# A change to a kernel

A Trainium2 kernel in raw Bass. Each change is traced through the code before it is run; then its result is given, and at the end why.

## The inputs

The reference program's inputs, by name, type and shape:

~~~text
L0_attn_u: float32 [1, 1024, 256]
L0_attn_in_proj_w: float32 [1288, 256]
L0_attn_out_proj_w: float32 [256, 512]
L0_attn_D: float32 [8]
L0_attn_dt_bias: float32 [8]
L0_attn_A_log: float32 [8]
L0_attn_bnorm_w: float32 [128]
L0_attn_cnorm_w: float32 [128]
L0_attn_ln_w: float32 [256]
L0_attn_ln_b: float32 [256]
L0_ffn_gate_w: float32 [64, 256]
L0_ffn_wg: float32 [64, 256, 96]
L0_ffn_wu: float32 [64, 256, 96]
L0_ffn_wd: float32 [64, 96, 256]
L0_c: float32 [1, 256]
L0_wmod: float32 [256, 1536]
L1_attn_wq_comp: float32 [256, 64]
L1_attn_wq_up: float32 [64, 2048]
L1_attn_wk: float32 [256, 128]
L1_attn_wv: float32 [256, 128]
L1_attn_q_norm_w: float32 [128]
L1_attn_k_norm_w: float32 [128]
L1_attn_sink_logit: float32 [16]
L1_attn_out_w1: float32 [4, 512, 256]
L1_attn_out_w2: float32 [1024, 256]
L1_ffn_gate_W_packed: int32 [2048, 128]
L1_ffn_gate_scales: float32 [2048, 8]
L1_ffn_up_W_packed: int32 [2048, 128]
L1_ffn_up_scales: float32 [2048, 8]
L1_ffn_down_W_packed: int32 [256, 1024]
L1_ffn_down_scales: float32 [256, 64]
L1_c: float32 [1, 256]
L1_wmod: float32 [256, 1536]
~~~

## The kernel

This version passes the check below. Parts that the changes do not touch are left out, as marked.

~~~python
import numpy as np
import concourse.bass as bass
from concourse import mybir
from contextlib import ExitStack
ARENA = 53100
def adaln_two_layers(nc, x_in, w_in, w_out, gate_w, wgu, wd, wmod, ccol, cols, rows, sinks, rope, consts,
                     wqc, wqup, wkv, w1, w2, gpk, upk, dpk, gsc, usc, dsc, out):
    f32, bf16, i16, i32, u32, f16 = (mybir.dt.float32, mybir.dt.bfloat16, mybir.dt.int16, mybir.dt.int32,
                                     mybir.dt.uint32, mybir.dt.float16)
    ALU = mybir.AluOpType
    ACT = mybir.ActivationFunctionType
    AX = mybir.AxisListType.X
    P = 128
    T = x_in.shape[0] // P
    DM = x_in.shape[1]
    KC = DM // P
    DI, H, HD, N = 512, 8, 64, 128
# ... lines 18 to 23 left out
    with ctx:
        def sem(name):
            return ctx.enter_context(nc.semaphore(name))
        with nc.sbuf_tensor("arena", [P, ARENA], f32) as arena:
            pass
        bank = [ctx.enter_context(nc.psum_tensor(f"bank{i}", [P, 512], f32)) for i in range(8)]
        def at(offset, *dims, parts=P):
            n = int(np.prod(dims))
            assert offset + n <= ARENA, (offset, dims)
            v = arena[0:parts, offset:offset + n]
            if len(dims) == 2:
                v = v.rearrange("p (a b) -> p a b", b=dims[1])
            elif len(dims) == 3:
                v = v.rearrange("p (a b c) -> p a b c", b=dims[1], c=dims[2])
            return v
# ... lines 39 to 44 left out
        mod = [at(4096, 6, DM), at(5632, 6, DM)]
# ... lines 46 to 69 left out
        A0 = 10560
        uT = at(A0, KC, T * P)
        zx = at(A0 + 2048, T, 2 * DI)
        zs, xs = zx[:, :, 0:DI], zx[:, :, DI:2 * DI]
        bc = at(A0 + 10240, T, 2 * N + H)
        state = at(A0 + 12352, 2, DI)
        w_in_s = at(A0 + 13376, KC, w_in.shape[2])
        w_out_s = at(A0 + 15952, 4, DM)
        cT = at(A0 + 16976, T, P)
        bT = at(A0 + 18000, T, P)
        bn = at(A0 + 19024, T, P)
        gate_s = at(A0 + 20048, KC, E)
        un = at(A0 + 20176, T, DM)
        Lm = at(A0 + 22224, 2, H * P)
        yT = at(A0 + 26320, 2, DI)
        un_y, yo_s = at(A0 + 20176, 2, DI), at(A0 + 21200, DI)
        junk = at(A0 + 28368, 2, P)
        dt = [at(A0 + 28624 + 64 * i, T * H) for i in range(4)]
        wmod_s = at(A0 + 22224, 2, KC, 6 * DM)
        scb = at(A0 + 12352, 4, P)
        A1 = A0 + 28880
        ss = at(A1, T, 2)
        rbc = at(A1 + 16, T * 2)
        dA = at(A1 + 32, T, H)
        ncs, ecs, dec, etot = (at(A1 + 96 + 64 * i, T, H) for i in range(4))
        nA = at(A1 + 352, H)
        zero = at(A1 + 360, 1024)
        gabs = at(A0 + 16976, 4, DM)
        X0 = A1 + 1392
        XB = X0 + 5120
        xD = [at(XB + 512 * t, DI) for t in range(T)]
        xdec = [at(XB + 4096 + 512 * t if t < 5 else A0 + 24272 + 512 * (t - 5), DI) for t in range(T - 1)]
        ld_x_wq, ld_con, ld_mod, ld_mod_rest, ld_small, ld_c_w12, ld_cols_wqup, ld_win, ld_wout, ld_gate = map(
            sem, ["ld_x_wq", "ld_con", "ld_mod", "ld_mod_rest", "ld_small", "ld_c_w12", "ld_cols_wqup", "ld_win", "ld_wout", "ld_gate"])
        zero_set, xin_zeroed = sem("zero_set"), sem("xin_zeroed")
        dve_chain, act_chain, pool_chain = sem("dve_chain"), sem("act_chain"), sem("pool_chain")
# ... lines 106 to 111 stand in the diff
        z_ready, xs_ready, bc_ready = map(sem, ["z_ready", "xs_ready", "bc_ready"])
        dt_abs, dt_log, dA_ready, cs_mm, decs_in, decs_ready = map(
            sem, ["dt_abs", "dt_log", "dA_ready", "cs_mm", "decs_in", "decs_ready"])
        rbc_ready, bcn_ready, bcT_mm, bcT_ready = map(sem, ["rbc_ready", "bcn_ready", "bcT_mm", "bcT_ready"])
        csrow_mm, G_mm, L_ready, M_ready = map(sem, ["csrow_mm", "G_mm", "L_ready", "M_ready"])
        xD_ready, xh_ready, xdec_ready, Yd_mm, Yo_mm, yo_ready, st_mm, state_ready, y_ready = map(
            sem, ["xD_ready", "xh_ready", "xdec_ready", "Yd_mm", "Yo_mm", "yo_ready", "st_mm", "state_ready", "y_ready"])
        yT_mm, yT_ready, o_mm, x1_ready = map(sem, ["yT_mm", "yT_ready", "o_mm", "x1_ready"])
        NS = 13
        PAIR = 4 * KC * FI + 2 * DM
        slot_at = [X0 + PAIR * (i + 1) if i < 3 else A0 + PAIR * (i - 3) if i < 6 else X0 if i == 6 else A0 + PAIR * (i - 4) for i in range(NS)]
        wgu_s = [at(o, 2, 2 * KC * FI) for o in slot_at]
        wd_s = [at(o + 4 * KC * FI, 2, DM, parts=FI) for o in slot_at]
        NX = 4
        xg = [at(XB + 5120 + 512 * i, 2, DM) for i in range(2)] + [at(XB + 512 * i, 2, DM) for i in range(2)]
        xgT = [at(XB + 1024 + 512 * i, 4, P) for i in range(2)]
        sg = [at(XB + 2048 + 256 * i, 2, FI) for i in range(2)]
        hid = [at(XB + 2560 + 256 * i, 2, FI) for i in range(2)]
        hidT = [at(XB + 3072 + 256 * i, 2 * P, parts=FI) for i in range(2)]
        ob = [at(XB + 3584 + 512 * i, 2, DM) for i in range(3)]
        NG = E // 4
        h2T = [at(A0 + 28368 + 256 * i, KC, P) for i in range(2)]
        R0 = A0 + 13376
        prob, slotv, wvalid, eqk = (at(R0 + 512 * i, T, E) for i in range(4))
        rest = at(R0 + 2048, E)
        mask_b, run_b = (at(A0 + 27904 + 256 * i, 256).bitcast(bf16).rearrange("p (a b) -> p a b", b=E) for i in range(2))
        top8 = at(A0 + 27344, T, TOPK)
        rmax, rsum = at(A0 + 27408, T), at(A0 + 27416, T)
# ... lines 140 to 151 left out
        gath = [at(A0 + 2048 * i, TOPK, DM) for i in range(2)]
        tmp2 = at(A0 + 11008, DM)
        B0 = A0 + 11520
# ... lines 155 to 159 left out
        D0 = A0 + 23808
# ... lines 161 to 168 left out
        w12_s = at(A0 + 4096, NH, DM)
        w2_s = at(A0 + 8192, 8, DM)
        wqc_s, wkv_s = at(A0 + 10240, KC, 2 * QD), at(A0 + 10496, KC, 2 * P)
# ... lines 172 to 180 left out
        aT = [at(X0 + 9472, NH, P), at(A0 + 8192, NH, P)]
# ... lines 182 to 204 left out
        places = [(A0 + 2048 * i, "gu_hi") for i in range(4)] + [(A0 + 8192, None)] + [(B0 + 2048 * i, "low") for i in range(6)] + [
# ... lines 206 to 209 left out
        gap = ctx.enter_context(nc.sbuf_tensor("gap", [P, A0], f32))
# ... lines 211 to 220 left out
        gu_hi = [at(A0 + 512 * i, 2, 2, P) for i in range(NT)]
# ... lines 222 to 228 left out
        def _(sp):
# ... lines 230 to 232 left out
            sp.dma_start(wmod_s[:, 0, :, 0:2 * DM], thirds[:, 0, :, 0:2 * DM]).then_inc(ld_mod, 16)
# ... lines 234 to 237 left out
            sp.dma_start(wmod_s[:, 0, :, 2 * DM:], thirds[:, 0, :, 2 * DM:]).then_inc(ld_mod_rest, 16)
            sp.dma_start(wmod_s[:, 1], thirds[:, 1]).then_inc(ld_mod_rest, 16)
# ... lines 240 to 294 left out
            for t in range(T):
                sp.wait_ge(fin_ready, t + 1)
                sp.dma_start(out[t * P:(t + 1) * P, :], x[:, t, :]).then_inc(out_stored, 16)
            sp.wait_ge(out_stored, 16 * T)
        @block.gpsimd
        def _(pool):
            pool.memset(zero, 0.0).then_inc(zero_set, 1)
            for v, value in ((ones, 1.0), (eps5, 1e-5), (eps6, 1e-6), (one_c, 1.0)):
                pool.memset(v, value).then_inc(pool_consts, 1)
            pool.memset(ones_b, 1.0).then_inc(pool_consts, 1)
            pool.wait_ge(ld_con, 16)
            pool.tensor_copy(ident_b, ident).then_inc(pool_consts, 1)
            pool.tensor_copy(strict_b, tri_strict).then_inc(pool_consts, 1)
            for b, m in ((mask_ssd_b, mask_ssd), (mask_first_b, mask_first), (mask_win_b, mask_win)):
                pool.tensor_copy(b.rearrange("p (r c) -> p r c", c=P), under(m, 4)).then_inc(pool_consts, 1)
            def by_head(v):
                return v.rearrange("p (a b) -> p a b", b=HD)
            pool.wait_ge(ld_small, 64)
            for t in range(T):
# ... lines 314 to 319 stand in the diff
            pool.wait_ge(ld_wout, 16)
            pool.tensor_tensor(w_out_s, w_out_s, under(mod[0][:, 2, :], 4), ALU.mult).then_inc(wout_ready, 1)
            pool.wait_ge(un_ready, T)
            for t in range(T):
                pool.tensor_tensor(h[:, t, :], h[:, t, :], mod[0][:, 2, :], ALU.mult).then_inc(pool_chain, 1)
                pool.wait_ge(pool_chain, t + 1)
                pool.tensor_tensor(x[:, t, :], x[:, t, :], h[:, t, :], ALU.add).then_inc(xh_ready, 1)
            pool.wait_ge(xin_zeroed, 16)
            for t in range(T):
                pool.wait_ge(slots_ready, t + 1)
                for k in range(TOPK):
                    pool.indirect_dma_start(xin, bass.IndirectOffsetOnAxis(scatter8[:, t, k:k + 1], 0), h[:, t, :], None,
                                            bounds_check=SLOTS - 1, oob_is_err=False).then_inc(scattered, 16)
            def load_rows(g):
                if g >= NX:
                    pool.wait_ge(xgT_mm, g - NX + 1)
                pool.dma_start(xg[g % NX], xin[4 * CAP * g:4 * CAP * (g + 1), :].rearrange("(q p) c -> p q c", p=P))\
                    .then_inc(xg_loaded[g % NX], 16)
            pool.wait_ge(scattered, 16 * T * TOPK)
# ... lines 339 to 379 left out
            for i in range(NT):
                pool.wait_ge(w_hi_ready, i + 1)
                cols = slice(i * P, (i + 1) * P)
                for a, w in enumerate((wg_s, wu_s)):
                    for j in range(2):
                        pool.tensor_tensor(rounded(w[:, j, cols]), w[:, j, cols], rounded(gu_hi[i][:, a, j]), ALU.subtract)
                pool.tensor_tensor(rounded(wdn_s[:, i, :]), wdn_s[:, i, :], rounded(dn_hi[i]), ALU.subtract).then_inc(w_split, 1)
        @block.scalar
        def _(act):
            chained = [0]
            def link(ins):
                chained[0] += 1
                ins.then_inc(act_chain, 1)
                act.wait_ge(act_chain, chained[0])
            def rsqrt(o, i, scale, eps, done):
                link(act.activation(o, i, ACT.Ln, bias=eps, scale=scale))
                act.activation(o, o, ACT.Exp, scale=-0.5).then_inc(done, 1)
            act.preload_act_table_set("natural_log_exp_and_others")
            act.wait_ge(ld_c_w12, 16)
# ... lines 399 to 405 stand in the diff
            copy_mod(0)
            act.wait_ge(ld_cols_wqup, 16)
            for s in range(T + 2):
                if s < T:
                    act.wait_ge(var_ready, 1 + s + 1)
                    rsqrt(rstd[1][:, s:s + 1], mv[1][:, s, 1:2], 1.0, eps5, rstd_ready)
                if 1 <= s <= T:
                    t = s - 1
                    act.wait_ge(rowsT_mm, t + 1)
                    for j in range(KC):
                        act.activation(uT[:, j, t * P:(t + 1) * P], bank[6 + t % 2][:, j * P:(j + 1) * P], ACT.Identity,
                                       scale=cols_s[:, j:j + 1], bias=cols_s[:, 2 + j:3 + j]).then_inc(rowsT_ready, 1)
                if s >= 2:
                    t = s - 2
                    act.wait_ge(proj_bc, t + 1)
                    if t >= 1:
                        act.wait_ge(bc_ready, t)
                    act.activation(bc[:, t, :], bank[t % 2][:, 0:2 * N + H], ACT.Copy)
                    for j in range(2):
                        ins = act.activation(junk[:, j, :], bank[t % 2][:, j * N:(j + 1) * N], ACT.Square,
                                             accum_out=ss[:, t, j:j + 1])
# ... lines 427 to 434 stand in the diff
            act.wait_ge(dt_abs, 1)
# ... lines 436 to 441 stand in the diff
            act.activation(dec, dec, ACT.Exp).then_inc(decs_ready, 1)
            def decay_matrices(t):
                act.wait_ge(csrow_mm, t + 1)
                if t >= 2:
                    act.wait_ge(Yd_mm, t - 1)
                for i in range(H):
                    ins = act.activation(Lm[:, t % 2, i * P:(i + 1) * P], bank[i // 4][:, (i % 4) * P:(i % 4 + 1) * P],
# ... lines 449 to 459 stand in the diff
            for s in range(T + 2):
                if 0 <= s - 2:
                    t = s - 2
                    act.wait_ge(rowsT_mm, T + t + 1)
                    if t >= 2:
                        act.wait_ge(logits_mm, t - 1)
                    for j in range(KC):
                        act.activation(h2T[t % 2][:, j, :], bank[6][:, j * P:(j + 1) * P], ACT.Identity,
                                       scale=h2_cols[:, KC + j:KC + j + 1], bias=h2_cols[:, j:j + 1]).then_inc(rowsT_ready, 1)
                if s + 1 < T:
                    decay_matrices(s + 1)
                if 0 <= s - 2:
                    act.wait_ge(lmax_ready, s - 1)
                    act.activation(prob[:, s - 2, :], prob[:, s - 2, :], ACT.Exp).then_inc(exp_ready, 1)
                if 1 <= s < T:
                    act.wait_ge(Yo_mm, s)
                    if s >= 2:
                        act.wait_ge(y_ready, s)
                    for i in range(H):
                        ins = act.activation(yo_s[:, i * HD:(i + 1) * HD], bank[4][:, i * HD:(i + 1) * HD], ACT.Copy, scale=ecs[:, s, i:i + 1])
                    ins.then_inc(yo_ready, 1)
                if 0 <= s - 1 < T:
# ... lines 482 to 485 left out
                    act.activation(yT[:, t % 2, :], bank[6][:, :], ACT.Copy).then_inc(yT_ready, 1)
# ... lines 487 to 499 left out
            def copy_hidden(g):
# ... lines 501 to 503 left out
                act.activation(hidT[g % 2], bank[4 + g % 2][0:FI, 0:2 * P], ACT.Copy).then_inc(hidT_ready, 1)
            def copy_out(g):
# ... lines 506 to 508 left out
                act.activation(ob[g % 3].rearrange("p a b -> p (a b)"), bank[6 + g % 2][:, :], ACT.Copy).then_inc(ob_ready, 1)
            copy_rows(0)
            for g in range(NG + 1):
# ... lines 512 to 515 left out
                if g < NG:
# ... lines 517 to 520 left out
                    act.activation(sg[g % 2], gate, ACT.Silu).then_inc(sg_ready, 1)
# ... lines 522 to 525 left out
            for q in range(NH // 2):
                act.wait_ge(w12_mm, q + 1)
                act.activation(w12_s[:, 2 * q:2 * q + 2, :].rearrange("p a b -> p (a b)"), bank[q % 4][:, :], ACT.Copy).then_inc(w12_ready, 1)
# ... lines 529 to 538 left out
            def rows_T(t):
                act.wait_ge(rowsT_mm, 2 * T + t + 1)
                act.activation(hT[:, :, WIN + t * P:WIN + (t + 1) * P], bank[2][:, 0:DM].rearrange("p (a b) -> p a b", b=P),
                               ACT.Copy).then_inc(rowsT_ready, 1)
            def copy_narrow(t):
# ... lines 544 to 546 left out
                act.activation(qcT, bank[0][:, 0:P], ACT.Copy).then_inc(qcT_ready, 1)
            def keys(t):
# ... lines 549 to 557 left out
                act.activation(qk[:, NH, :], o, ACT.Copy, scale=rk).then_inc(k_copied, 1)
            def copy_queries_0(t):
# ... lines 560 to 564 left out
                act.activation(qk[:, 0:4, :].rearrange("p a b -> p (a b)"), bank[7][:, :], ACT.Copy).then_inc(q_copied, 1)
            def copy_queries_T_0(t):
# ... lines 567 to 569 left out
                act.activation(qT[:, :, 0:4, :].rearrange("p s a b -> p a s b"),
                               bank[7][:, :].rearrange("p (a s b) -> p a s b", a=4, s=2), ACT.Copy).then_inc(qT_ready, 1)
            def copy_queries_1(t):
# ... lines 573 to 577 left out
                act.activation(qk[:, 4:8, :].rearrange("p a b -> p (a b)"), bank[2][:, :], ACT.Copy).then_inc(q_copied, 1)
            def copy_queries_T_1(t):
# ... lines 580 to 582 left out
                act.activation(qT[:, :, 4:8, :].rearrange("p s a b -> p a s b"),
                               bank[1][:, :].rearrange("p (a s b) -> p a s b", a=4, s=2), ACT.Copy).then_inc(qT_ready, 1)
            def copy_queries_2(t):
# ... lines 586 to 588 left out
                act.activation(qk[:, 8:12, :].rearrange("p a b -> p (a b)"), bank[5][:, :], ACT.Copy).then_inc(q_copied, 1)
            def copy_queries_T_2(t):
# ... lines 591 to 593 left out
                act.activation(qT[:, :, 8:12, :].rearrange("p s a b -> p a s b"),
                               bank[3][:, :].rearrange("p (a s b) -> p a s b", a=4, s=2), ACT.Copy).then_inc(qT_ready, 1)
            def copy_queries_3(t):
# ... lines 597 to 599 left out
                act.activation(qk[:, 12:16, :].rearrange("p a b -> p (a b)"), bank[3][:, :], ACT.Copy).then_inc(q_copied, 1)
            def copy_queries_T_3(t):
# ... lines 602 to 604 left out
                act.activation(qT[:, :, 12:16, :].rearrange("p s a b -> p a s b"),
                               bank[6][:, :].rearrange("p (a s b) -> p a s b", a=4, s=2), ACT.Copy).then_inc(qT_ready, 1)
            def copy_keys_T(t):
                act.wait_ge(qT_mm, 5 * t + 1)
                act.activation(kT[:, WIN + t * P:WIN + (t + 1) * P], bank[3][:, 0:P], ACT.Copy, scale=wqk).then_inc(qT_ready, 1)
# ... lines 610 to 617 left out
            def copy_scales(t):
# ... lines 619 to 621 left out
                act.activation(rx[t % 2], bank[7][:, 0:2 * PR], ACT.Copy).then_inc(rx_ready, 1)
            def values(t):
# ... lines 624 to 627 left out
                act.activation(Vw[(2 * t + 1) % 4], o[:, P:2 * P], ACT.Copy)
                act.activation(Vw[(2 * t) % 4], o[:, 2 * P:3 * P], ACT.Copy).then_inc(v_ready, 1)
# ... lines 630 to 638 left out
            def copy_probs_T_a(t):
# ... lines 640 to 642 left out
                act.activation(PT[:, 0:4, :].rearrange("p a b -> p (a b)"), bank[0][:, :], ACT.Copy)
                act.activation(PT[:, 4:8, :].rearrange("p a b -> p (a b)"), bank[1][:, :], ACT.Copy).then_inc(PT_ready, 1)
            def copy_attended_a(t):
# ... lines 646 to 648 left out
                for i, o in enumerate((bank[7], bank[0])):
                    ins = act.activation(aT[t % 2][:, 8 * i:8 * i + 8, 0:64], o[:, :].rearrange("p (a b) -> p a b", b=64), ACT.Copy)
# ... lines 651 to 660 left out
            def copy_probs_T_b(t):
                act.wait_ge(PT_mm, 2 * t + 2)
                act.wait_ge(av_mm, 2 * t + 1)
                act.activation(PT[:, 0:4, :].rearrange("p a b -> p (a b)"), bank[2][:, :], ACT.Copy)
                act.activation(PT[:, 4:8, :].rearrange("p a b -> p (a b)"), bank[5][:, :], ACT.Copy).then_inc(PT_ready, 1)
            def copy_attended_b(t):
# ... lines 667 to 669 left out
                for i, o in enumerate((bank[0], bank[2])):
                    ins = act.activation(aT[t % 2][:, 8 * i:8 * i + 8, 64:128], o[:, :].rearrange("p (a b) -> p a b", b=64), ACT.Copy)
                ins.then_inc(av_ready, 1)
            def copy_mlp_rows_T(t):
                act.wait_ge(h4T_mm, t + 1)
                act.wait_ge(kv_mm, min(t + 2, T))
                act.activation(hT[:, :, WIN + t * P:WIN + (t + 1) * P], bank[5][:, 0:DM].rearrange("p (a b) -> p a b", b=P),
                               ACT.Copy).then_inc(h4T_ready, 1)
# ... lines 678 to 730 left out
            for n in range(2 * NT):
# ... lines 732 to 735 left out
                if n == 1:
                    act.wait_ge(h4T_mm, T)
                    act.activation(hT[:, :, WIN + (T - 1) * P:WIN + T * P], bank[4][:, 0:DM].rearrange("p (a b) -> p a b", b=P),
                                   ACT.Copy).then_inc(h4T_ready, 1)
        @block.vector
        def _(dve):
            chained = [0]
            def link(ins):
                chained[0] += 1
                ins.then_inc(dve_chain, 1)
                dve.wait_ge(dve_chain, chained[0])
# ... lines 747 to 752 left out
            link(dve.tensor_scalar(silu_t, silu_t, 1.0, None, ALU.add))
            link(dve.reciprocal(silu_t, silu_t))
            link(dve.tensor_tensor(silu_c, silu_t, ccol_s, ALU.mult))
            dve.tensor_copy(scb, over(silu_c, P)).then_inc(silu_ready, 1)
            dve.wait_ge(ld_x_wq, 16)
            for t in range(T):
                ins = moments(x[:, t, :], t, mv[0])
            ins.then_inc(var_ready, 1)
            dve.wait_ge(mod_copied, 1)
            link(dve.tensor_scalar(mod[0][:, 1, :], mod[0][:, 1, :], 1.0, None, ALU.add))
            dve.wait_ge(rstd_ready, 1)
            for t in range(T + 1):
                if t < T:
                    link(normed(h[:, t, :], x[:, t, :], t, mv[0], rstd[0]))
                    link(dve.tensor_tensor(h[:, t, :], h[:, t, :], mod[0][:, 1, :], ALU.mult))
                    link(dve.tensor_tensor(h[:, t, :], h[:, t, :], mod[0][:, 0, :], ALU.add))
                    moments(h[:, t, :], t, mv[1]).then_inc(var_ready, 1)
                if t >= 1:
                    dve.wait_ge(rstd_ready, 1 + t)
                    normed(un[:, t - 1, :], h[:, t - 1, :], t - 1, mv[1], rstd[1]).then_inc(un_ready, 1)
            dve.wait_ge(ld_small, 64)
            dve.wait_ge(ld_cols_wqup, 16)
# ... lines 775 to 793 stand in the diff
            dve.scalar_tensor_tensor(dt[1], dt[0], -1.0, dt[0], ALU.mult, ALU.min).then_inc(dt_abs, 1)
            link(dve.tensor_scalar(dt[0], dt[0], 0.0, None, ALU.max))
            dve.wait_ge(dt_log, 2)
            link(dve.tensor_tensor(dt[3], dt[0], dt[2], ALU.add))
            dve.scalar_tensor_tensor(dA, dtv[3], -1.0, under(nA, T), ALU.mult, ALU.mult).then_inc(dA_ready, 1)
            dve.wait_ge(rbc_ready, 1)
            def bc_norms(t):
                dve.tensor_scalar(bn[:, t, :], bc[:, t, 0:N], rbc[:, 2 * t:2 * t + 1], None, ALU.mult).then_inc(bcn_ready, 1)
                dve.tensor_scalar(bc[:, t, N:2 * N], bc[:, t, N:2 * N], rbc[:, 2 * t + 1:2 * t + 2], None,
                                  ALU.mult).then_inc(bcn_ready, 1)
            bc_norms(0)
            bc_norms(1)
            dve.wait_ge(cs_mm, 1)
            cs, tot = bank[4][:, 0:T * H], bank[4][:, T * H:2 * T * H]
            flat = lambda v: v.rearrange("p a b -> p (a b)")
            link(dve.tensor_scalar(flat(ncs), cs, -1.0, None, ALU.mult))
            dve.tensor_tensor(flat(dec), flat(ncs), tot, ALU.add).then_inc(decs_in, 1)
            for t in range(2, T):
                bc_norms(t)
            for q in range(T // 2):
                dve.wait_ge(bcT_mm, q + 1)
# ... lines 815 to 820 stand in the diff
                dve.wait_ge(L_ready, t + 1)
                dve.wait_ge(G_mm, t + 1)
                dve.tensor_tensor(M, M, under(bank[2][:, 0:P], H), ALU.mult).then_inc(M_ready, 1)
            def state_after(s):
                dve.wait_ge(st_mm, s + 1)
                new = state[:, (s + 1) % 2, :]
                if s == 0:
                    dve.tensor_copy(new, bank[5][:, :]).then_inc(state_ready, 1)
                else:
                    link(dve.tensor_tensor(hd(new), hd(state[:, s % 2, :]), over(etot[:, s, :], HD), ALU.mult))
                    dve.tensor_tensor(new, new, bank[5][:, :], ALU.add).then_inc(state_ready, 1)
            def less_maximum(t):
                logit = bank[6][:, 2 * P:2 * P + E]
                dve.wait_ge(logits_mm, t + 1)
                link(dve.tensor_reduce(rmax[:, t:t + 1], logit, AX, ALU.max))
                dve.tensor_scalar(prob[:, t, :], logit, rmax[:, t:t + 1], None, ALU.subtract).then_inc(lmax_ready, 1)
            def choose(t):
                dve.wait_ge(exp_ready, t + 1)
                link(dve.max(top8[:, t, :], prob[:, t, :]))
                link(dve.match_replace(rest, top8[:, t, :], prob[:, t, :], -1.0))
                if t >= 1:
                    dve.tensor_tensor(run_b[:, t, :], run_b[:, t - 1, :], mask_b[:, t - 1, :], ALU.add)
                dve.tensor_scalar(mask_b[:, t, :], rest, 0.0, None, ALU.is_lt).then_inc(mask_ready, 1)
            def place_rows(t):
# ... lines 845 to 852 left out
                dve.tensor_scalar(scatter8[:, t, :], slot8[:, t, :], -1.0, NOWHERE, ALU.mult, ALU.add).then_inc(slots_ready, 1)
# ... lines 854 to 858 left out
            for s in range(T + 2):
# ... lines 860 to 867 left out
                if s < T:
                    dve.wait_ge(Yd_mm, s + 1)
                    if s >= 1:
                        dve.wait_ge(yo_ready, s)
                        y = un_y[:, s % 2, :]
                        link(dve.tensor_tensor(y, yo_s, bank[3][:, :], ALU.add))
                        dve.tensor_tensor(zs[:, s, :], zs[:, s, :], y, ALU.mult).then_inc(y_ready, 1)
                    else:
                        dve.tensor_tensor(zs[:, s, :], zs[:, s, :], bank[3][:, :], ALU.mult).then_inc(y_ready, 1)
                if 0 <= s - 1 < T:
# ... lines 878 to 880 left out
                    dve.tensor_tensor(x[:, t, :], x[:, t, :], bank[7][:, 0:DM], ALU.add).then_inc(x1_ready, 1)
# ... lines 882 to 890 left out
            link(dve.tensor_reduce(rsum, eqk, AX, ALU.add))
# ... lines 892 to 894 left out
            link(dve.tensor_scalar(eqk[:, :, 0:TOPK], slot8, -1.0, NOWHERE, ALU.mult, ALU.add))
            link(dve.tensor_scalar(gather8, eqk[:, :, 0:TOPK], float(SLOTS - 1), None, ALU.min))
            for k in range(TOPK):
                link(dve.tensor_tensor(eqk, slotv, over(slot8[:, :, k], E), ALU.is_equal))
                link(dve.tensor_tensor(eqk, eqk, wvalid, ALU.mult))
                ins = dve.tensor_reduce(w8[:, :, k], eqk, AX, ALU.add)
# ... lines 901 to 940 left out
            def combine(t):
# ... lines 942 to 944 left out
                for k in range(1, TOPK):
                    link(dve.scalar_tensor_tensor(g[:, 0, :], g[:, k, :], w8[:, t, k:k + 1], g[:, 0, :], ALU.mult, ALU.add))
                link(dve.tensor_tensor(g[:, 1, :], g[:, 0, :], mod[0][:, 5, :], ALU.mult))
                dve.tensor_tensor(x[:, t, :], x[:, t, :], g[:, 1, :], ALU.add).then_inc(x2_ready, 1)
                dve.wait_ge(x2_ready, t + 1)
            def shift_scale(dst, t, m, mean_var, rs):
                link(dve.tensor_scalar(dst, x[:, t, :], mean_var[:, 0:1], rs, ALU.subtract, ALU.mult))
                link(dve.tensor_tensor(dst, dst, mod[1][:, m + 1, :], ALU.mult))
                return dve.tensor_tensor(dst, dst, mod[1][:, m, :], ALU.add)
# ... lines 954 to 962 left out
            def residual(t):
                dve.wait_ge(out_mm, t + 1)
                link(dve.tensor_tensor(tmp2, bank[4][:, 0:DM], mod[1][:, 2, :], ALU.mult))
                link(dve.tensor_tensor(x[:, t, :], x[:, t, :], tmp2, ALU.add))
# ... lines 967 to 973 left out
            def square_sums(t):
# ... lines 975 to 978 left out
                dve.tensor_reduce(ssq[:, 0:8], tmp[:, 0:8, :], AX, ALU.add)
                dve.tensor_reduce(ssq[:, 8:NH], tmp[:, 8:NH, :], AX, ALU.add).then_inc(ssq_ready, 1)
# ... lines 981 to 987 left out
            def rotated(t):
# ... lines 989 to 991 left out
                dve.tensor_tensor(qk[:, :, 32:64], tmp[:, :, 64:96], tmp[:, :, 96:128], ALU.add).then_inc(rope_dve, 1)
            def maxima_a(t):
# ... lines 994 to 1004 left out
                dve.tensor_tensor(e, sinks_s, m, ALU.add).then_inc(mx_ready, 1)
            def over_sums_a(t):
                dve.wait_ge(p_ready, 2 * t + 1)
                link(dve.tensor_tensor(den[0], den[0], es[0], ALU.add))
                link(dve.reciprocal(den[0], den[0]))
                dve.tensor_tensor(Pb[0], Pb[0], over(den[0], P), ALU.mult).then_inc(pn_ready, 1)
            def maxima_b(t):
# ... lines 1012 to 1022 left out
                dve.tensor_tensor(e, sinks_s, m, ALU.add).then_inc(mx_ready, 1)
            def over_sums_b(t):
                dve.wait_ge(p_ready, 2 * t + 2)
                link(dve.tensor_tensor(den[1], den[1], es[1], ALU.add))
# ... lines 1027 to 1071 left out
            for n in range(2 * NT):
                dve.wait_ge(gl_ready, n + 1)
                if n >= 3:
                    dve.wait_ge(dn_mm, n - 2)
                link(dve.tensor_tensor(it[n % 3], gl[n % 3], bank[2 * (n % 3) + 1][:, :], ALU.mult))
                link(high(it_hi[n % 3], it[n % 3]))
                dve.tensor_tensor(rounded(it[n % 3]), it[n % 3], rounded(it_hi[n % 3]), ALU.subtract).then_inc(it_ready, 1)
                if n + 3 < NT:
                    weights_high(n + 3)
                if n == 8:
                    split_rows(4, 4)
                if n % NT == NT - 1:
                    half = n // NT
                    dve.wait_ge(dn_mm, n + 1)
                    for i in range(4):
                        t = 4 * half + i
                        if t >= 1:
                            dve.wait_ge(fin_ready, t)
                        link(dve.tensor_tensor(tmp2, bank[6 + i // 2][:, (i % 2) * DM:(i % 2 + 1) * DM], mod[1][:, 5, :], ALU.mult))
                        dve.tensor_tensor(x[:, t, :], x[:, t, :], tmp2, ALU.add).then_inc(fin_ready, 1)
        @block.tensor
        def _(pe):
# ... lines 1094 to 1103 stand in the diff
                for j in range(KC):
                    ins = mm(o[:, 0:hi - lo], uT[:, j, t * P:(t + 1) * P], w_in_s[:, j, lo:hi], start=j == 0, stop=j == KC - 1)
                ins.then_inc(done, 1)
            pe.wait_ge(silu_ready, 1)
            pe.wait_ge(ld_mod, 16)
            modulation(0)
            pe.wait_ge(ld_con, 16)
            for s in range(T + 1):
                if s < T:
                    pe.wait_ge(un_ready, s + 1)
                    if s >= 2:
                        pe.wait_ge(rowsT_ready, 2 * (s - 1))
                    for j in range(KC):
                        ins = pe.transpose(bank[6 + s % 2][:, j * P:(j + 1) * P], un[:, s, j * P:(j + 1) * P], ident)
                    ins.then_inc(rowsT_mm, 1)
                if s >= 1:
                    t = s - 1
                    if t == 0:
                        pe.wait_ge(ld_win, 16)
                    pe.wait_ge(rowsT_ready, 2 * (t + 1))
                    if t >= 2:
                        pe.wait_ge(bc_ready, t - 1)
# ... lines 1126 to 1141 stand in the diff
            mm(bank[4][:, 0:T * H], tri, dAf)
            mm(bank[4][:, T * H:2 * T * H], ones, dAf).then_inc(cs_mm, 1)
            def cs_rows(t):
                if t >= 1:
                    pe.wait_ge(L_ready, t)
                for i in range(H):
                    mm(bank[i // 4][:, (i % 4) * P:(i % 4 + 1) * P], dA[:, t, i:i + 1].to_broadcast([P, P]), tri,
                       start=i % 4 == 0, stop=False, skip_group_check=True)
                for i in range(2):
# ... lines 1151 to 1156 stand in the diff
                    pe.wait_ge(bcT_ready, q)
                for i in range(2):
# ... lines 1159 to 1167 stand in the diff
            pe.wait_ge(mod_rest_ready, 1)
            for i, row in enumerate((3, 4)):
                for j in range(KC):
                    ins = pe.transpose(bank[4][:, (2 * i + j) * P:(2 * i + j + 1) * P], mod[0][:, row, j * P:(j + 1) * P], ident)
            ins.then_inc(cols_mm, 1)
            for s in range(T + 2):
                if s + 1 < T:
                    cs_rows(s + 1)
                if 0 <= s - 2:
                    t = s - 2
                    pe.wait_ge(h2_ready, t + 1)
                    pe.wait_ge(yT_ready, t + 1)
                    for j in range(KC):
                        ins = pe.transpose(bank[6][:, j * P:(j + 1) * P], h[:, t, j * P:(j + 1) * P], ident)
                    ins.then_inc(rowsT_mm, 1)
                if s + 1 < T:
                    pe.wait_ge(M_ready, s + 1)
                    mm(bank[2][:, 0:P], bT[:, s + 1, :], cT[:, s + 1, :]).then_inc(G_mm, 1)
                if s < T:
                    if s == 0:
                        pe.wait_ge(z_ready, T)
                    if s < T - 1:
# ... lines 1190 to 1194 left out
                        mm(bank[5][:, :], bn[:, s, :], xdec[s]).then_inc(st_mm, 1)
                    if s >= 1:
# ... lines 1197 to 1199 left out
                        mm(bank[4][:, :], cT[:, s, :], state[:, s % 2, :]).then_inc(Yo_mm, 1)
                if 0 <= s - 2:
# ... lines 1202 to 1204 left out
                    pe.wait_ge(rowsT_ready, 2 * T + 2 * t + 2)
                    for j in range(KC):
                        ins = mm(bank[6][:, 2 * P:2 * P + E], h2T[t % 2][:, j, :], gate_s[:, j, :], start=j == 0, stop=j == KC - 1)
                    ins.then_inc(logits_mm, 1)
                if s < T:
# ... lines 1210 to 1212 left out
                    mm(bank[3][:, :], ident, xD[s], start=True, stop=False, skip_group_check=True)
                if 0 <= s - 1 < T:
# ... lines 1215 to 1218 left out
                    for j in range(4):
                        ins = pe.transpose(bank[6][:, j * P:(j + 1) * P], zs[:, t, j * P:(j + 1) * P], ident)
                    ins.then_inc(yT_mm, 1)
                if s < T:
                    pe.wait_ge(M_ready, s + 1)
                    for i in range(H):
                        ins = mm(bank[3][:, i * HD:(i + 1) * HD], Lm[:, s % 2, i * P:(i + 1) * P], xs[:, s, i * HD:(i + 1) * HD],
                                 start=False, stop=True, skip_group_check=True)
                    ins.then_inc(Yd_mm, 1)
                if 0 <= s - 1 < T:
# ... lines 1229 to 1234 left out
                    for j in range(4):
                        ins = mm(bank[7][:, 0:DM], yT[:, t % 2, j * P:(j + 1) * P], w_out_s[:, j, :], start=j == 0, stop=j == 3)
                    ins.then_inc(o_mm, 1)
                if 0 <= s - 2:
# ... lines 1239 to 1243 left out
                    mm(bank[5][:, 0:E], strict_b, mask_b[:, t, :], stop=False)
                    mm(bank[5][:, 0:E], ones_b, run_b[:, t, :], start=False).then_inc(pos_mm, 1)
# ... lines 1246 to 1253 left out
            def gate_up(g):
# ... lines 1255 to 1257 left out
                for i in range(2):
                    q = 2 * g + i
                    pe.wait_ge(w_loaded[q % NS], 32 * (q // NS + 1))
                    for j in range(KC):
                        for e in range(2):
                            w = wgu_s[q % NS][:, e, :].rearrange("p (a j f) -> p a j f", a=2, j=KC)
                            ins = mm(bank[2 + g % 2][64 * e:64 * e + CAP, 2 * FI * i:2 * FI * (i + 1)],
# ... lines 1265 to 1273 left out
            def down(g):
# ... lines 1275 to 1277 left out
                for i in range(2):
                    for e in range(2):
                        ins = mm(bank[6 + g % 2][64 * e:64 * e + CAP, i * DM:(i + 1) * DM],
# ... lines 1281 to 1296 left out
            for i in range(NH):
                if i % 2 == 0 and i >= 8:
                    pe.wait_ge(w12_ready, i // 2 - 3)
                for j in range(2):
                    ins = mm(bank[(i // 2) % 4][:, (i % 2) * DM:(i % 2 + 1) * DM], w12_s[:, i, j * P:(j + 1) * P],
# ... lines 1302 to 1312 left out
            def queries_narrow(t):
                pe.wait_ge(rowsT_ready, 4 * T + t + 1)
# ... lines 1315 to 1318 left out
                for j in range(KC):
                    ins = mm(bank[0][:, 0:P], wqc_s[:, j, :], hT[:, j, WIN + t * P:WIN + (t + 1) * P], start=j == 0, stop=j == KC - 1)
                ins.then_inc(qcT_mm, 1)
            def keys_values(t):
                pe.wait_ge(rowsT_ready, 4 * T + t + 1)
# ... lines 1324 to 1326 left out
                for j in range(KC):
                    mm(o[:, 0:2 * P], hT[:, j, WIN + t * P:WIN + (t + 1) * P], wkv_s[:, j, :], start=j == 0, stop=j == KC - 1)
                for j in range(KC):
                    ins = mm(o[:, 2 * P:3 * P], hT[:, j, t * P:(t + 1) * P], wkv_s[:, j, P:2 * P], start=j == 0, stop=j == KC - 1)
                ins.then_inc(kv_mm, 1)
            def queries_01(t):
# ... lines 1333 to 1337 left out
                pe.wait_ge(rowsT_ready, 4 * T + t + 1)
                mm(bank[7][:, :], qcT[0:64, :], wqup_s[0:64, 0:512])
                mm(bank[2][:, :], qcT[64:128, :], wqup_s[64:128, 0:512]).then_inc(q_mm, 1)
            def queries_23(t):
# ... lines 1342 to 1348 left out
                mm(bank[5][:, :], qcT[0:64, :], wqup_s[0:64, 512:1024])
                mm(bank[3][:, :], qcT[64:128, :], wqup_s[64:128, 512:1024]).then_inc(q_mm, 1)
# ... lines 1351 to 1390 left out
            def scores_a(t):
# ... lines 1392 to 1396 left out
                for i, o in enumerate((bank[0], bank[1])):
                    mm(o[:, :], ident_b, mask_first_b if t == 0 else mask_win_b, start=True, stop=False, skip_group_check=True)
                    for j in range(4):
                        p = 4 * i + j
                        ins = mm(o[:, j * P:(j + 1) * P], qT[:, 0, 2 * p:2 * p + 2, :].rearrange("p a b -> p (a b)"), keys,
# ... lines 1402 to 1411 left out
            def attend_a(t):
# ... lines 1413 to 1416 left out
                for i, o in enumerate((bank[7], bank[0])):
                    ins = mm(o[:, :], Vw[(2 * t + 0) % 4], PT[:, 4 * i:4 * i + 4, :])
                ins.then_inc(av_mm, 1)
            def scores_b(t):
# ... lines 1421 to 1425 left out
                for i, o in enumerate((bank[3], bank[6])):
                    mm(o[:, :], ident_b, mask_win_b, start=True, stop=False, skip_group_check=True)
                    for j in range(4):
                        p = 4 * i + j
                        ins = mm(o[:, j * P:(j + 1) * P], qT[:, 1, 2 * p:2 * p + 2, :].rearrange("p a b -> p (a b)"), keys,
                                 start=False, stop=True, skip_group_check=True)
                ins.then_inc(s_mm, 1)
            def probs_T_b(t):
# ... lines 1434 to 1439 left out
                pe.wait_ge(rowsT_ready, 4 * T + min(t + 3, T))
# ... lines 1441 to 1444 left out
            def attend_b(t):
# ... lines 1446 to 1449 left out
                for i, o in enumerate((bank[0], bank[2])):
                    ins = mm(o[:, :], Vw[(2 * t + 1) % 4], PT[:, 4 * i:4 * i + 4, :])
                ins.then_inc(av_mm, 1)
            def scales_to_scores(t):
                pe.wait_ge(rq_ready, t + 1)
                pe.wait_ge(qT_ready, 5 * t + 3)
                for i in range(2):
                    for par in range(2):
                        ins = mm(bank[7][64 * par:64 * par + 64, PR * i:PR * (i + 1)], ident[:, 64 * i:64 * i + 64], rq[:, par:NH:2])
                ins.then_inc(rx_mm, 1)
            def project_out_a(t):
# ... lines 1461 to 1463 left out
                for i in range(0, 5):
                    mm(bank[4][:, 0:DM], aT[t % 2][:, i, :], w12_s[:, i, :], start=i == 0, stop=i == NH - 1, skip_group_check=True)
            def project_out_b(t):
                pe.wait_ge(av_ready, 2 * t + 2)
                for i in range(5, 11):
                    mm(bank[4][:, 0:DM], aT[t % 2][:, i, :], w12_s[:, i, :], start=i == 0, stop=i == NH - 1, skip_group_check=True)
            def project_out_c(t):
# ... lines 1471 to 1473 left out
                for i in range(11, 16):
                    ins = mm(bank[4][:, 0:DM], aT[t % 2][:, i, :], w12_s[:, i, :], start=i == 0, stop=i == NH - 1, skip_group_check=True)
# ... lines 1476 to 1534 left out
            def mlp_down(n):
# ... lines 1536 to 1539 left out
                for j in range(4):
                    hi, lo = (v[n % 3][:, j * P:(j + 1) * P] for v in (it_hi, it))
                    for k, (l, r) in enumerate(((hi, dn_hi[i]), (hi, wdn_s[:, i, :]), (lo, dn_hi[i]))):
                        ins = mm(bank[6 + j // 2][:, (j % 2) * DM:(j % 2 + 1) * DM], rounded(l), rounded(r),
                                 start=i == 0 and j % 2 == 0 and k == 0, stop=i == NT - 1 and k == 2, skip_group_check=True)
                ins.then_inc(dn_mm, 1)
            for n in range(2 * NT):
# ... lines 1547 to 1560 left out
                for a, w in enumerate((wg_s, wu_s)):
                    for j in range(2):
                        hi, lo = gu_hi[i][:, a, j, :], w[:, j, i * P:(i + 1) * P]
                        xhi, xlo = h4_hi[half][:, j, :], hT[:, j, toks]
                        for k, (l, r) in enumerate(((hi, xhi), (hi, xlo), (lo, xhi))):
                            ins = mm(bank[2 * (n % 3) + a][:, :], rounded(l), rounded(r), start=j == 0 and k == 0,
# ... lines 1567 to 1627 left out
~~~

## The check

Each version is built for the chip and then run in the instruction-level simulator with its race detector on. The run must end, and the outputs must be finite and agree with the reference within bounds. A version can fail by a data race, a semaphore race, a deadlock, NaN or inf, wrong values, a read of memory that it has not written, or a refusal by the build. The simulator fills memory that was never written with NaN and refuses most reads of bytes that still belong to an earlier tile.

## Change 1, to the kernel above

~~~diff
--- before.py
+++ after.py
@@ -106,6 +106,7 @@
         pool_consts = sem("pool_consts")
         exp_c, silu_ready, mod_mm, mod_copied, = map(sem, ["exp_c", "silu_ready", "mod_mm", "mod_copied"])
         mod_rest_ready = sem("mod_rest_ready")
+        MOD_BANK, Z_BANK = (4, 5, 6, 7, 5, 6), (3, 7, 5, 6)
         var_ready, rstd_ready = sem("var_ready"), sem("rstd_ready")
         un_ready, rowsT_mm, rowsT_ready = sem("un_ready"), sem("rowsT_mm"), sem("rowsT_ready")
         proj_z, proj_x, proj_bc = sem("proj_z"), sem("proj_x"), sem("proj_bc")
@@ -314,6 +315,7 @@
                 pool.wait_ge(xs_ready, t + 1)
                 pool.tensor_tensor(by_head(xD[t]), by_head(xs[:, t, :]), over(rows_s[:, 0:H], HD), ALU.mult).then_inc(xD_ready, 1)
             pool.wait_ge(decs_ready, 3)
+            pool.wait_ge(bcn_ready, 2 * T)
             for t in range(T - 1):
                 pool.tensor_tensor(by_head(xdec[t]), by_head(xs[:, t, :]), over(dec[:, t, :], HD), ALU.mult).then_inc(xdec_ready, 1)
             pool.wait_ge(mod_rest_ready, 1)
@@ -399,7 +401,7 @@
             act.activation(silu_t, ccol_s, ACT.Exp, scale=-1.0).then_inc(exp_c, 1)
             def copy_mod(n):
                 act.wait_ge(mod_mm, n + 1)
-                act.activation(at(4096 + 512 * n, 512), bank[4 + n % 2][:, :], ACT.Copy).then_inc(mod_copied, 1)
+                act.activation(at(4096 + 512 * n, 512), bank[MOD_BANK[n]][:, :], ACT.Copy).then_inc(mod_copied, 1)
             act.wait_ge(pool_consts, 4)
             act.wait_ge(var_ready, 1)
             rsqrt(rstd[0], mv[0][:, :, 1], 1.0, eps5, rstd_ready)
@@ -427,8 +429,6 @@
                     ins.then_inc(bc_ready, 1)
                     act.wait_ge(proj_x, t + 1)
                     act.activation(xs[:, t, :], bank[2 + t % 2][:, :], ACT.Copy).then_inc(xs_ready, 1)
-                if 4 <= s < 9:
-                    copy_mod(s - 3)
             act.wait_ge(bc_ready, T)
             act.wait_ge(ld_small, 64)
             act.activation(nA, rows_s[:, 16:24], ACT.Exp).then_inc(dt_log, 1)
@@ -436,6 +436,7 @@
             link(act.activation(dt[2], dt[1], ACT.Exp))
             act.activation(dt[2], dt[2], ACT.Ln, bias=1.0).then_inc(dt_log, 1)
             rsqrt(rbc, ss.rearrange("p a b -> p (a b)"), 1.0 / N, eps5, rbc_ready)
+            copy_mod(1)
             act.wait_ge(decs_in, 1)
             act.activation(ecs.rearrange("p a b -> p (a b)"), bank[4][:, 0:T * H], ACT.Exp).then_inc(decs_ready, 1)
             act.activation(etot.rearrange("p a b -> p (a b)"), bank[4][:, T * H:2 * T * H], ACT.Exp).then_inc(decs_ready, 1)
@@ -449,11 +450,13 @@
                                          ACT.Exp, bias=ncs[:, t, i:i + 1])
                 ins.then_inc(L_ready, 1)
             decay_matrices(0)
+            for n in range(2, 6):
+                copy_mod(n)
             act.wait_ge(L_ready, 1)
             act.preload_act_table_set("silu_and_others")
             for t in range(T):
                 act.wait_ge(proj_z, t + 1)
-                act.activation(zs[:, t, :], bank[(6, 7, 5, 3)[t % 4]][:, :], ACT.Silu).then_inc(z_ready, 1)
+                act.activation(zs[:, t, :], bank[Z_BANK[t % 4]][:, :], ACT.Silu).then_inc(z_ready, 1)
             act.wait_ge(z_ready, T)
             act.preload_act_table_set("natural_log_exp_and_others")
             act.wait_ge(decs_ready, 3)
@@ -775,19 +778,6 @@
             link(dve.tensor_tensor(wbc, cols_s[:, 4:5], cols_s[:, 5:6], ALU.mult))
             link(dve.tensor_tensor(wqk, cols_s[:, 6:7], cols_s[:, 7:8], ALU.mult))
             link(dve.tensor_scalar(wqk, wqk, 1.0 / float(np.sqrt(128.0)), None, ALU.mult))
-            dve.wait_ge(mod_copied, 6)
-            for i in range(2):
-                for j in (1, 4):
-                    if i or j == 4:
-                        dve.tensor_scalar(mod[i][:, j, :], mod[i][:, j, :], 1.0, None, ALU.add)
-                    g, a = mod[i][:, j + 1, :], gabs[:, 2 * i + j // 4, :]
-                    link(dve.scalar_tensor_tensor(a, g, -1.0, g, ALU.mult, ALU.max))
-                    link(dve.tensor_scalar(a, a, 0.25, None, ALU.max))
-                    link(dve.tensor_scalar(g, g, 0.0, 2.0, ALU.is_ge, ALU.mult))
-                    ins = dve.scalar_tensor_tensor(g, g, -1.0, a, ALU.add, ALU.mult)
-                    if i == 0 or j == 1:
-                        link(ins)
-            ins.then_inc(mod_rest_ready, 1)
             dve.wait_ge(bc_ready, T)
             dtv = [d.rearrange("p (a b) -> p a b", b=H) for d in dt]
             link(dve.tensor_tensor(dtv[0], bc[:, :, 2 * N:], under(rows_s[:, 8:16], T), ALU.add))
@@ -815,6 +805,20 @@
                 both = bank[2][:, :].rearrange("p (t a b) -> p a t b", a=2, b=P)
                 dve.tensor_copy(bT[:, 2 * q:2 * q + 2, :], both[:, 0])
                 dve.tensor_scalar(cT[:, 2 * q:2 * q + 2, :], both[:, 1], wbc, None, ALU.mult).then_inc(bcT_ready, 1)
+            dve.wait_ge(mod_copied, 6)
+            for i in range(2):
+                for j in (1, 4):
+                    if i or j == 4:
+                        dve.tensor_scalar(mod[i][:, j, :], mod[i][:, j, :], 1.0, None, ALU.add)
+                    g, a = mod[i][:, j + 1, :], gabs[:, 2 * i + j // 4, :]
+                    link(dve.scalar_tensor_tensor(a, g, -1.0, g, ALU.mult, ALU.max))
+                    link(dve.tensor_scalar(a, a, 0.25, None, ALU.max))
+                    link(dve.tensor_scalar(g, g, 0.0, 2.0, ALU.is_ge, ALU.mult))
+                    ins = dve.scalar_tensor_tensor(g, g, -1.0, a, ALU.add, ALU.mult)
+                    if j == 4:
+                        ins.then_inc(mod_rest_ready, 1)
+                    else:
+                        link(ins)
             hd = lambda v: v.rearrange("p (a b) -> p a b", b=HD)
             def make_M(t):
                 M = Lm[:, t % 2, :].rearrange("p (a b) -> p a b", b=P)
@@ -1094,10 +1098,10 @@
             def mm(o, lhsT, rhs, start=True, stop=True, **kw):
                 return pe.matmul(o, lhsT, rhs, start=start, stop=stop, **kw)
             def modulation(n):
-                if n >= 2:
-                    pe.wait_ge(mod_copied, n - 1)
+                if n >= 4:
+                    pe.wait_ge(mod_copied, n - 2)
                 for j in range(KC):
-                    ins = mm(bank[4 + n % 2][:, :], scb[:, 2 * (n // 3) + j, :], wmod_s[:, n // 3, j, (n % 3) * 512:(n % 3 + 1) * 512],
+                    ins = mm(bank[MOD_BANK[n]][:, :], scb[:, 2 * (n // 3) + j, :], wmod_s[:, n // 3, j, (n % 3) * 512:(n % 3 + 1) * 512],
                              start=j == 0, stop=j == KC - 1)
                 ins.then_inc(mod_mm, 1)
             def project(t, o, lo, hi, done):
@@ -1126,16 +1130,8 @@
                         pe.wait_ge(xs_ready, t - 1)
                     project(t, bank[t % 2], 2 * DI, 2 * DI + 2 * N + H, proj_bc)
                     project(t, bank[2 + t % 2], DI, 2 * DI, proj_x)
-                if 3 <= s < 8:
-                    if s == 3:
-                        pe.wait_ge(ld_mod_rest, 32)
-                    modulation(s - 2)
-            pe.wait_ge(rowsT_ready, 2 * T)
-            pe.wait_ge(mod_copied, 6)
-            for t in range(4):
-                if t == 3:
-                    pe.wait_ge(xs_ready, T)
-                project(t, bank[(6, 7, 5, 3)[t]], 0, DI, proj_z)
+            pe.wait_ge(ld_mod_rest, 32)
+            modulation(1)
             pe.wait_ge(dA_ready, 1)
             pe.wait_ge(pool_consts, 10)
             dAf = dA.rearrange("p a b -> p (a b)")
@@ -1151,6 +1147,9 @@
                     ins = mm(bank[i][:, :], ident_b, mask_ssd_b, start=False, stop=True, skip_group_check=True)
                 ins.then_inc(csrow_mm, 1)
             cs_rows(0)
+            pe.wait_ge(rowsT_ready, 2 * T)
+            modulation(2)
+            pe.wait_ge(xs_ready, T)
             for q in range(T // 2):
                 pe.wait_ge(bcn_ready, 4 * q + 4)
                 if q >= 1:
@@ -1159,9 +1158,14 @@
                     pe.transpose(bank[2][:, 2 * i * P:(2 * i + 1) * P], bn[:, 2 * q + i, :], ident)
                     ins = pe.transpose(bank[2][:, (2 * i + 1) * P:(2 * i + 2) * P], bc[:, 2 * q + i, N:2 * N], ident)
                 ins.then_inc(bcT_mm, 1)
-                t = 4 + q
-                pe.wait_ge(z_ready, t - 3)
-                project(t, bank[(6, 7, 5, 3)[q]], 0, DI, proj_z)
+                if q < 3:
+                    modulation(3 + q)
+            for t in range(T):
+                if 1 <= t < 4:
+                    pe.wait_ge(mod_copied, 3 + t)
+                if t >= 4:
+                    pe.wait_ge(z_ready, t - 3)
+                project(t, bank[Z_BANK[t % 4]], 0, DI, proj_z)
             pe.wait_ge(bcT_ready, T // 2)
             mm(bank[2][:, 0:P], bT[:, 0, :], cT[:, 0, :]).then_inc(G_mm, 1)
             pe.wait_ge(decs_ready, 3)
~~~

### Trace

1. The diff, hunk by hunk.
 - Sems: adds `MOD_BANK = (4,5,6,7,5,6)` and `Z_BANK = (3,7,5,6)`.
 - Pool: adds `bcn_ready >= 2*T` before the `xdec` writes.
 - ACT: `copy_mod(n)` reads `bank[MOD_BANK[n]]`. The calls at s = 4..8 go; copy 1 moves after `rbc`, copies 2..5 after `decay_matrices(0)`. The z copies use `Z_BANK`.
 - DVE: the block that writes `mod` and `gabs` moves from before `bc_ready` to after the `bT`/`cT` loop. `mod_rest_ready` is incremented twice.
 - PE: modulation 1 moves before the `cs` matmuls, 2 after `cs_rows(0)`, 3..5 into the `bcT` loop. All z projections follow that loop.

2. Sizes. `mod` at 4096 and 5632 gives 6·DM = 1536, so DM = 256 and KC = 2. `uT` fills 2048 = 2·T·128, so T = 8. `MOD_BANK` and `Z_BANK` have 6 and 4 entries, which fits n = 0..5 and t % 4.

3. PSUM banks of modulation. Modulation 1 writes bank 5, which has no earlier user in the printed loop (0..3 for projections, 6 and 7 for transposes). Modulation 2 writes bank 6 after `rowsT_ready >= 16`, so the ACT reads of banks 6 and 7 are done. Modulation 3 writes bank 7, covered by the same wait. Modulation 4 reuses bank 5 after `mod_copied >= 2` (copies 0 and 1). Modulation 5 reuses bank 6 after `mod_copied >= 3` (copy 2). These close.

4. PSUM banks of z. t = 0 uses bank 3 after `xs_ready >= 8`. t = 1 uses bank 7 after `mod_copied >= 4`, t = 2 bank 5 after 5, t = 3 bank 6 after 6. t = 4 uses bank 3 after `z_ready >= 1`, and t = 7 uses bank 6 after 4. Banks 0 and 1 in `cs_rows(0)` follow `dA_ready`, which follows DVE's `bc_ready >= T`. Bank 2 in the `bcT` loop follows `xs_ready >= 8`. These close.

5. Can the new order deadlock? PE modulation 1 needs `ld_mod_rest` only. `dA_ready` comes from DVE after ACT's `dt_log`, and ACT reaches that without mod copies 1..5. ACT `copy_mod(1)` needs `mod_mm >= 2`, already issued. ACT then takes `decs_in`, `csrow_mm >= 1` and copies 2..5. PE at q = 1 issues modulation 4 (needs 2), at q = 2 modulation 5 (needs 3, from copy 2, which needs `mod_mm >= 3`). DVE waits for 6 only after its four `bcT` copies, which PE issues without DVE's moved block. No cycle.

6. `mod_rest_ready` now reaches 1 at i = 0, j = 4 and 2 at i = 1, j = 4. The printed waiters, Pool (`mod[0][:, 2, :]`) and PE (`mod[0]` rows 3 and 4), need only `mod[0]`. The i = 0, j = 1 result is linked; row 4's `+ 1.0` precedes linked instructions on DVE's FIFO queue. Both uses close.

7. SBUF lifetime of `wmod_s`. It starts at A0+22224, with 3072 words per half and 1536 per j. Modulation 1 reads 22736..23248 and 24272..24784 (offsets from A0). Modulation 2 reads 23248..23760 and 24784..25296.
 `decay_matrices(0)` writes `Lm` slot 0, 22224..23248, after `csrow_mm >= 1`, issued after modulations 0 and 1. The Trainium skill's tensor-engine page says matmuls complete in program order, so this closes. Slot 1 (23248..24272) is written after `csrow_mm >= 2`, after modulation 2 as well.

8. What about `xdec[5]` and `xdec[6]`? They lie at 24272..24784 and 24784..25296. `xdec[5]` overlaps modulation 1. Pool's `decs_ready >= 3` follows `decs_in`, which follows `cs_mm`, issued after modulation 1; closed.
 `xdec[6]` is exactly the range that modulation 2 reads at j = 1. Pool waits for `decs_ready >= 3` and `bcn_ready >= 16`. The third `decs_ready` increment is on ACT before `decay_matrices(0)`, hence before `copy_mod(2)` waits for `mod_mm >= 3`. DVE's sixteen `bcn_ready` increments come from `bc_norms(0..7)`, all before DVE's first `bcT_mm` wait, needing at most `cs_mm`. PE issues `cs_mm`, then `cs_rows(0)`, then modulation 2. Nothing Pool waits on depends on modulation 2. The Pool write and the PE read of 24784..25296 are unordered. The seven Pool operations take time, so the read would usually come first, but no semaphore says so.

9. The moved DVE block and `gabs`. `gabs = at(A0 + 16976, 4, DM)` spans 16976..18000. `cT = at(A0 + 16976, T, P)` spans the same 1024 words. In the kernel before the change, `gabs` was scratch used before `cT` existed. Now DVE first writes all of `cT` for q = 0..3, incrementing `bcT_ready` to 4, then waits for `mod_copied >= 6` and writes `a`:
 - i = 0, j = 1: `gabs[0]`, over `cT[0]` and `cT[1]`
 - i = 0, j = 4: `gabs[1]`, over `cT[2..3]`
 - i = 1: `gabs[2]` and `gabs[3]`, over `cT[4..7]`
 Is `cT` dead by then? No. PE reads `cT[:, 0, :]` in `mm(bank[2][:, 0:P], bT[:, 0, :], cT[:, 0, :])`, and later `cT[:, s + 1, :]` for G and `cT[:, s, :]` for Yo.

10. Ordering of the first such read. PE waits for `bcT_ready >= 4`, which DVE gave before the `gabs` writes. The z projections wait for `mod_copied` and `z_ready`, both from ACT. PE's `mod_rest_ready >= 1` wait comes after this matmul. In the other direction, DVE's `mod_copied >= 6` needs modulation 5 only, issued before the z projections and before the G matmul. So the DVE write to `cT[0]` and the PE read have no order in either direction: a second unordered pair.

11. The later reads. G for s + 1 waits for `M_ready`, incremented by DVE after the whole block, so these reads are ordered but see scale magnitudes in place of C. Even without a detector the SSD outputs would be wrong.

12. Other movement: `scb` shares `state` (A0+12352), but `state` is first written after `st_mm`, issued after modulation 5; closed. The upper half of `wmod_s`, 25296..28368, shares `yT`, whose write follows `yT_mm`, also later on PE.

13. Weighing. The banks and waits hold. Two SBUF lifetimes do not: `xdec[6]` against modulation 2, and `gabs` against `cT`. Both give accesses that nothing orders, met before any output is compared. The `cT` overwrite also makes values wrong, but that would show only at the end, so the forecast is a data race, with wrong values as the fallback.

Verdict before the run: it fails with a data race (chance of passing: 3 in 100).

### Result

The version failed with a data race.

~~~text
RaceCondition: Single-core race (core 0)
WRITE(arena) without proper synchronization with prior op READ(arena) which is PE instruction #66, but this WRITE is only synchronized with PE instructions through #54.
Prior Instruction I-4590 :  PE Matmult out=[dt.float32@bank6_set:[[512, 128], [1, 512]]] in=[dt.float32@arena_set+35344:[[53100, 128], [1, 512]], dt.float32@arena_set+23040:[[53100, 128], [1, 128]]] start_tensor_calc=False stop_tensor_calc=True tile_size=(128, 128) tile_position=(0, 0)  update:S[mod_mm]++1
Current Instruction I-347 :  PL TensorTensor out=[dt.float32@arena_set+35344:[[53100, 128], [1, 512]]] in=[dt.float32@arena_set+19264:[[53100, 128], [1, 512]], dt.float32@arena_set+39712:[[53100, 128], [1, 8], [0, 64]]] op=AluOpType.mult  update:S[xdec_ready]++1
~~~

## Trying a fix

Step 8: `arena_set+35344` is A0+24784, `xdec[6]`; I-4590 is modulation 2 into `bank6`, and `xdec_ready` marks Pool's write. Pool needs `mod_mm >= 3`. Steps 9 to 11: `gabs` needs memory other than live `cT`; `yT`'s 1024 words are free after `mod_copied >= 6`.

~~~diff
--- before.py
+++ after.py
@@ -95,5 +95,5 @@
         nA = at(A1 + 352, H)
         zero = at(A1 + 360, 1024)
-        gabs = at(A0 + 16976, 4, DM)
+        gabs = at(A0 + 26320, 4, DM)
         X0 = A1 + 1392
         XB = X0 + 5120
@@ -317,4 +317,5 @@
             pool.wait_ge(decs_ready, 3)
             pool.wait_ge(bcn_ready, 2 * T)
+            pool.wait_ge(mod_mm, 3)
             for t in range(T - 1):
                 pool.tensor_tensor(by_head(xdec[t]), by_head(xs[:, t, :]), over(dec[:, t, :], HD), ALU.mult).then_inc(xdec_ready, 1)
~~~

The third `mod_mm` increment is on modulation 2's last matmul and needs nothing from Pool, so the wait orders the read without a cycle. `gabs` fills A0+26320 to A0+27344, after all modulation reads of `wmod_s`; DVE passes this block before giving the results that lead to `yT_mm`. The main risk is a left-out user of that range, or a left-out load that relied on the earlier place of the z projections. Chance of passing: 82 in 100.

The patched version passed the check.

The pass confirms that the two edits together leave no fault that the check finds; neither was run alone, nor was the patched version run on a chip. They cure both lifetimes and keep the new order. The statement above that the third increment needs nothing from Pool goes too far: PE waits for `pool_consts >= 10` before modulation 2. Pool gives those increments before it reaches the new wait, so there is still no cycle. Placed before the loop, `mod_mm >= 3` also holds back `xdec[0]` to `xdec[5]`, which do not need it; a wait before t = 6 alone would leave them free of it. The forecast allows for left-out users of the range.

## Why change 1 failed

The deciding rule comes from the code: a write that reuses a region must be ordered after the last read of it, and where another engine reads, a wait must give that order, directly or through other waits. In the passing kernel all modulations preceded `cs_mm` on PE, so `decs_ready` gave that cover, and DVE finished with `gabs` before it first wrote `cT`. The skill's overview calls unsynchronised access to the same memory a real hazard, so on a chip the weights could be overwritten under PE.

The trace in hindsight. The forecast was right, and by the reported pair. Step 8 decided it: same range, same Pool write, same matmul. Step 8's remark that the read "would usually come first" is a timing guess: the message lists the read as the prior operation, but that is one simulated run. Step 12 closes `yT` by a `yT_mm` wait that stands in left-out lines. The printed lines give the order too: before its first copy to `yT`, ACT waits for `Yo_mm >= 1`, which PE gives after modulation 5 and after `M_ready >= 1`, and DVE gives that after the moved block. The new place of `gabs` still rests on there being no left-out user of the range in between.

The failing run settles step 8. It does not settle steps 9 to 11, the overlap of `gabs` and `cT` at A0 + 16976; that fault follows from the code, but the message never names it. The patched version lacks it, and its pass does not show what that overlap alone would have done.

To carry over. When work that reads an aliased arena region is moved later on its engine, recheck each writer that reuses the region: the waits that used to imply the read was over may now be met before it is issued. Do the same for scratch moved past the first write of the buffer it shares.
